# A change to a kernel

A Trainium2 kernel in raw Bass. Each change is traced through the code before it is run; then its result is given, and at the end why.

## The inputs

From the reference program:

~~~python
kernel_name = 'mk_macaron_d2_jaxref_r8_85de09'
~~~

The reference program's inputs, by name, type and shape:

~~~text
L0_attn_in_features: float32 [4, 512, 128]
L0_attn_q_proj_weight: float32 [128, 128]
L0_attn_k_proj_weight: float32 [128, 128]
L0_attn_v_proj_weight: float32 [128, 128]
L0_attn_o_proj_weight: float32 [128, 128]
L0_ffn_gate_w: float32 [16, 128]
L0_ffn_gate_bias: float32 [16]
L0_ffn_Wg: float32 [16, 64, 128]
L0_ffn_Wu: float32 [16, 64, 128]
L0_ffn_Wd: float32 [16, 128, 64]
L0_ffn_Ws_g: float32 [128, 128]
L0_ffn_Ws_u: float32 [128, 128]
L0_ffn_Ws_d: float32 [128, 128]
L1_attn_Wa: float32 [128, 128]
L1_attn_Wx: float32 [128, 128]
L1_attn_ba: float32 [128]
L1_attn_bx: float32 [128]
L1_attn_Lam: float32 [128]
L1_ffn_wg: float32 [128, 8]
L1_ffn_w1: float32 [8, 128, 512]
L1_ffn_b1: float32 [8, 512]
L1_ffn_w2: float32 [8, 512, 128]
L1_ffn_b2: float32 [8, 128]
~~~

## The kernel

This version passes the check below. Parts that the changes do not touch are left out, as marked.

~~~python
from contextlib import ExitStack
import concourse.bass as bass
from concourse import mybir
F32 = mybir.dt.float32
F32R = mybir.dt.float32r
BF16 = mybir.dt.bfloat16
U32 = mybir.dt.uint32
ALU = mybir.AluOpType
ACT = mybir.ActivationFunctionType
X = mybir.AxisListType.X
XY = mybir.AxisListType.XY
P = 128
B, S = 4, 512
TB = S // P
NT = B * TB
E0, I0, G0, TOPG, TOPK = 16, 64, 4, 2, 4
NH, DH = 16, 8
HG = NH // 4
E1, H1 = 8, 512
CAP = B * S // E1
HC = H1 // P
R_TOK, R_GATE, R_MEAN, R_RSTD, ROW = P, P + 1, P + 2, P + 3, P + 4
# ... lines 23 to 31 left out
ST_F0, ST_AT, ST_F1, ST_M0, ST_RG, ST_M1 = range(6)
# ... lines 33 to 36 left out
def build(nc, x_in, wup, wdn, proj, w1, w2, vecs, bias0, b2, consts, out):
    ctx = ExitStack()
    with ctx:
        def sb(name, shape, dt=F32):
            return ctx.enter_context(nc.sbuf_tensor(name, shape, dt))
        def sem(name):
            return ctx.enter_context(nc.semaphore(name))
        xs = sb("xs", [P, NT, ROW])
# ... lines 45 to 48 left out
        xh = [sb(f"xh{i}", [P, S], F32R) for i in range(3)]
        xl = [sb(f"xl{i}", [P, S], F32R) for i in range(3)]
# ... lines 51 to 53 left out
        trib = sb("trib", [P, P], BF16)
        onesb = sb("onesb", [P, P], BF16)
# ... lines 56 to 68 left out
        b0s = sb("b0s", [P, E0])
# ... lines 70 to 74 left out
        sig = sb("sig", [P, TB * E0])
        sfc = sb("sfc", [P, TB * E0])
        msk = sb("msk", [P, TB * E0])
        gt4 = sb("gt4", [P, 6, TB * G0 * 2])
        cmpg = sb("cmpg", [P, TB, G0, 2, G0], BF16)
        cmpe = sb("cmpe", [P, TB, E0, 2, E0], BF16)
        rank = sb("rank", [P, TB * E0])
        tsum = sb("tsum", [P, 3, TB])
        cw = sb("cw", [P, 2, TB, E0])
        qraw = [sb(f"qraw{i}", [P, S], F32R) for i in range(2)]
        qaug = [sb(f"qaug{i}", [P, S], F32R) for i in range(2)]
        qkh = sb("qkh", [P, S], F32R)
        krow = [sb(f"krow{i}", [P, S], F32R) for i in range(2)]
# ... lines 88 to 93 left out
        ots = [pair[:, S * i:S * i + S] for i in range(2)]
        orec = sb("orec", [P, TB, 4])
        oh_, ol_ = sb("oh_", [P, S], F32R), sb("ol_", [P, S], F32R)
        otok = [pair[:, 1024 + S * i:1024 + S * i + S].rearrange("p (t h c) -> p t h c", t=TB, h=NH) for i in range(2)]
        lg, ex, wt, we = (sb(n, [P, 2 * TB, E1]) for n in ("lg", "ex", "wt", "we"))
        t4 = sb("t4", [P, 7, 2 * TB])
        ohb = sb("ohb", [P, NT, E1], BF16)
        idx_s, idx_t = sb("idx_s", [P, NT], U32), sb("idx_t", [P, NT], U32)
        xd = sb("xd", [P, NT, ROW])
        xe = [sil[:, i, 0:CAP].rearrange("p (t d) -> p t d", d=P) for i in range(2)]
        dh, dl = ([x[i][:, 0:CAP] for i in range(2)] for x in (xh, xl))
        hT = [pair[:, 1024 * i:1024 * i + 1024].rearrange("p (c t) -> p c t", c=HC) for i in range(2)]
        eos = [act[:, i, 0:CAP].rearrange("p (t d) -> p t d", d=P) for i in range(2)]
        empty = sb("empty", [P, ROW])
        rr, ii = arena_f[:, 0:2048], arena_f[:, 2048:4096]
        xf = sb("xf", [P, B * S])
        aa = xn[:, :, :].rearrange("p t d -> p (t d)")
        c8, one = sb("c8", [P, 1]), sb("one", [P, 1])
        ps = ctx.enter_context(nc.psum_tensor("ps", [P, 8, 512], F32))
        GU = [ps[:, 2 * i:2 * i + 2, :] for i in range(2)]
        TRB = [ps[:, 4 + i, :] for i in range(2)]
        YB = ps[:, 6, :]
        MB = ps[:, 7, :]
        SL = [ps[:, 2 * i:2 * i + 2, :].rearrange("p a b -> p (a b)") for i in range(3)]
        disp = [nc.dram_tensor(f"disp{m}", (E1 * CAP, ROW), F32, kind="Internal").ap() for m in range(2)]
# ... lines 119 to 124 stand in the diff
        c_cast = sem("c_cast")
        presets = sem("presets")
        pool_own = sem("pool_own")
        w_hi, w_lo = sem("w_hi"), sem("w_lo")
        dve = sem("dve")
        ln_stat, ln_rstd, ln_xn = sem("ln_stat"), sem("ln_rstd"), sem("ln_xn")
        xt_hi, xt_lo = sem("xt_hi"), sem("xt_lo")
        misc, misc_free = sem("misc"), sem("misc_free")
# ... lines 133 to 143 left out
        d_hi, up1, ha, hb, dn1, eo_done = (sem(n) for n in ("d_hi", "up1", "ha", "hb", "dn1", "eo_done"))
        eo_out = [sem(f"eo_out{i}") for i in range(2)]
        gat = [sem(f"gat{b}") for b in range(B)]
# ... lines 147 to 149 left out
        NG, NU, NF = B * HG, 6 * B * HG, 3 * NT
# ... lines 151 to 157 left out
        L0_FRONT = [(0, "S"), (2, "A"), (3, "T"), (5, "R"), (6, "r0"), (7, "r1"), (8, "r2"), (9, "r3"), (10, "r4")]
        L1_FRONT = [(0, "S"), (2, "A"), (3, "T"), (4, "R1"), (5, "m1"), (6, "C"), (7, "m2"), (7, "m3")]
        front("pre", 0, ST_F0, 0, L0_FRONT)
        for b in range(1, B):
            front("f0", 3 * TB * (b - 1), ST_F0, b, L0_FRONT)
        for i in range(-14, NU + 17):
            for name, every, shift, count in (("S", 24, -14, B), ("A", 24, -12, B), ("T", 24, -10, B), ("V", 24, -8, B),
                                              ("M", 6, 7, NG), ("Q", 6, -4, NG), ("K", 6, -3, NG), ("OT", 6, 17, NG),
                                              ("FT", 24, 37, B), ("PO", 24, 40, B)):
                n, rest = divmod(i - shift, every)
                if rest == 0 and 0 <= n < count:
                    if i < 0:
                        put("f0", NF + 2 + i, name, ST_AT, n)
                    elif i < len(STEPS):
                        put("at", i, name, ST_AT, n)
                    else:
                        put("f1", i - len(STEPS), name, ST_AT, n)
        front("at", NU - 2, ST_F1, 0, L0_FRONT[:4] + [(6, "r0"), (7, "r1"), (8, "r2"), (9, "r3"), (10, "r4")])
        for b in range(1, B):
            front("f1", 3 * TB * (b - 1), ST_F1, b, L0_FRONT)
# ... lines 178 to 185 stand in the diff
        def beside(key, i):
            return side.get((key, i), ())
        KEYS = [("pre", 11), ("f0", NF + 3), ("at", len(STEPS)), ("f1", NF + 3), ("m0", 8), ("rg", len(RG_ORDER)), ("m1", 0)]
        nmisc, plan_pe, slots, norms = [], [], [], []
        def use(*op):
            plan_pe.append(op)
            nmisc.append(op)
        for key, count in KEYS:
            for i in range(count):
                for op in beside(key, i):
                    if op[0] == "G":
                        plan_pe.append(op)
                    if op[0] == "S":
                        norms.append(op[1:])
                    if op[0] in ("T", "R", "R1", "C", "V", "Q", "K", "M", "OT", "FT", "PO", "YT"):
                        use(*op)
# ... lines 202 to 208 left out
                if key == "at":
                    if i < NU:
                        slots.append(("P1", i))
                        plan_pe.append(("P1", 0, i))
                    if 0 <= i - 8 < NU:
                        slots.append(("P2", i - 8))
                        plan_pe.append(("P2", 0, i - 8))
# ... lines 216 to 228 stand in the diff
        PRESETS = 1 + 1 + 2 + 2 + 1
        hi_at = {op: i for i, op in enumerate(op for op in nmisc if op[0] in "TQK")}
        block = ctx.enter_context(nc.Block())
# ... lines 232 to 240 stand in the diff
            sp.dma_start(xs[:, 0:TB, 0:P], xv[:, 0:TB, :]).then_inc(in_x, 16)
            sp.dma_start(cst[:, :], consts).then_inc(in_c, 16)
            sp.dma_start(stage[:, 0:W_N], wup).then_inc(in_w, 16)
# ... lines 244 to 246 left out
            sp.dma_start(xs[:, TB:NT, 0:P], xv[:, TB:NT, :]).then_inc(in_xr, 16)
            sp.dma_start(b2s[:, :, :], b2.partition_broadcast(P)).then_inc(in_v, 16)
            sp.wait_ge(presets, PRESETS)
            for m in range(2):
                sp.dma_start(disp[m].rearrange("(t p) d -> p t d", p=P),
                             empty[:, :].unsqueeze(1).broadcast_to([P, NT, ROW])).then_inc(zeroed, 16)
            sp.wait_ge(w_lo, 1)
            sp.dma_start(stage[:, 0:PJ_N], proj).then_inc(in_w, 16)
            def key_rows(g):
                sp.wait_ge(misc_free, at["K", ST_AT, g] + 1)
                if g >= 3:
                    sp.wait_ge(p2_done, 6 * (g - 2))
                for h in range(4):
                    r = slice(32 * h, 32 * h + 32)
# ... lines 261 to 266 left out
            def by_token(dram, b):
                return dram[S * b:S * b + S, :].rearrange("(t p) d -> p t d", p=P)
            for m in range(2):
                for b in range(B):
                    if m == 0:
                        sp.wait_ge(y_read, NT + TB * (b + 1))
                    else:
                        sp.wait_ge(misc_free, at["YT", ST_RG, b] + 1)
                    sp.dma_start(by_token(tok_out[m], b), xs[:, TB * b:TB * b + TB, 0:P]).then_inc(kept, 16)
                for e in range(E1):
                    sp.wait_ge(scat, 16 * NT * (m + 1))
                    n = CAP // P
                    sp.dma_start(xd[:, n * e:n * e + n, :],
                                 disp[m][CAP * e:CAP * e + CAP, :].rearrange("(t p) d -> p t d", p=P)).then_inc(in_xd[e], 16)
                for i in range(2):
                    sp.wait_ge(eo_out[i], 16 * NT // 2 * (m + 1))
                if m == 0:
                    for b in range(B):
                        sp.dma_start(xs[:, TB * b:TB * b + TB, 0:P], by_token(x_mid, b)).then_inc(gat[b], 16)
            sp.wait_ge(kept, 16 * 2 * B)
        @block.gpsimd
        def _(pool):
# ... lines 289 to 291 left out
            pool.memset(empty[:, R_TOK:R_TOK + 1], 2.0 * E1 * CAP).then_inc(presets, 1)
            def power(st, b):
                L = ln[st, b]
                pool.wait_ge(ln_stat, L + 1)
                pool.tensor_tensor(xs[:, TB * b:TB * b + TB, R_RSTD], veps[:, L % 2, :], mhalf[:, :],
                                   ALU.pow).then_inc(ln_rstd, 1)
            def square(b):
                sl = slice(S * b, S * b + S)
                pool.wait_ge(rg_a, b + 1)
                pool.tensor_tensor(rr[:, sl], aa[:, sl], aa[:, sl], ALU.mult).then_inc(rg_a2, 1)
            def weigh(s, i):
# ... lines 303 to 307 left out
                pool.wait_ge(routed, B * s + t // TB + 1)
                a = act[:, n % 3, :].rearrange("p (e i) -> p e i", i=I0)
                c = cw[:, (t // TB) % 2, t % TB, 8 * k:8 * k + 8].unsqueeze(2).broadcast_to([P, 8, I0])
                pool.tensor_tensor(a, a, c, ALU.mult).then_inc(cw_done, 1)
# ... lines 312 to 317 left out
            def dispatch(st, b):
                m = 0 if st == ST_M0 else 1
# ... lines 320 to 322 left out
                tiles = router_tiles(st, b)
                for t in range(tiles.start, tiles.stop):
                    pool.indirect_dma_start(
                        out=disp[m], out_offset=bass.IndirectOffsetOnAxis(ap=idx_s[:, t:t + 1], axis=0),
                        in_=xs[:, t, :], in_offset=None,
                        bounds_check=E1 * CAP - 1, oob_is_err=False).then_inc(scat, 16)
            def collect(m):
                pool.wait_ge(kept, 16 * B * (m + 1))
                for e in range(E1):
                    pool.wait_ge(eo_done, E1 * m + e + 1)
                    pool.wait_ge(eo_idx, E1 * m + e + 1)
                    for t in range(CAP // P):
                        n = CAP // P * e + t
                        pool.indirect_dma_start(
                            out=tok_out[m], out_offset=bass.IndirectOffsetOnAxis(ap=idx_t[:, n:n + 1], axis=0),
                            in_=eos[e % 2][:, t, :], in_offset=None,
# ... lines 339 to 346 stand in the diff
                        square(b)
            for key, count in KEYS:
                for i in range(count):
# ... lines 350 to 354 left out
                if key == "pre":
# ... lines 356 to 362 left out
                    pool.memset(onesb[:, :], 1.0).then_inc(presets, 1)
                if key in ("m0", "m1"):
                    collect(int(key[1]))
        @block.scalar
        def _(sc):
            def split_hi(dst, src, wait, value):
                sc.wait_ge(wait, value)
                sc.copy(dst, src).then_inc(w_hi, 1)
            sc.wait_ge(in_c, 16)
            for d, c in ((identb, C_ID), (maskb, C_MASK), (trib, C_TRI)):
                sc.copy(d[:, :], cst[:, c:c + P]).then_inc(c_cast, 1)
            sc.copy(meb[:, :], cst[:, C_ME:C_ME + 512]).then_inc(c_cast, 1)
            sc.copy(mgb[:, :], cst[:, C_MG:C_MG + 32]).then_inc(c_cast, 1)
            split_hi(wuh[:, :], stage[:, 0:W_N], in_w, 16)
# ... lines 377 to 385 stand in the diff
                sc.wait_ge(misc, at["R", st, b] + 1)
                if b or s:
                    sc.wait_ge(routed, B * s + b)
                sc.activation(sig[:, :], MB[:, 0:TB * E0], ACT.Sigmoid).then_inc(misc_free, 1)
# ... lines 390 to 396 left out
            def evac(s, i):
# ... lines 398 to 402 left out
                sc.copy(actT[:, n % 2, 0:w], TRB[n % 2][:, 0:w]).then_inc(at_done, 1)
# ... lines 404 to 412 left out
            def besides(key, i):
                for name, st, n in beside(key, i):
                    op = (name, st, n)
                    if name == "T":
# ... lines 417 to 419 left out
                    if name == "V":
                        sc.wait_ge(misc, at[op] + 1)
# ... lines 422 to 425 left out
                        sc.copy(va[n % 2][:, :, :, 0:DH],
                                MB.rearrange("p (t h c) -> p t h c", h=NH, c=DH)).then_inc(misc_free, 1)
                    if name == "Q":
                        sc.wait_ge(misc, at[op] + 1)
                        sc.copy(qkh[:, :], MB).then_inc(xt_hi, 1)
                    if name == "K":
                        sc.wait_ge(misc, at[op] + 1)
                        sc.activation(qkh[:, :], MB, ACT.Identity, bias=cst[:, C_KB:C_KB + 1]).then_inc(xt_hi, 1)
                    if name == "FT":
# ... lines 435 to 441 stand in the diff
                        sc.wait_ge(rg_mm, n + 1)
                        for k, dst in ((0, rr), (1, ii)):
                            ins = sc.activation(dst[:, S * n:S * n + S], GU[n % 2][:, k, :], ACT.Sigmoid,
                                                bias=vec[:, V_BA + k:V_BA + k + 1])
                        ins.then_inc(rg_sig, 1)
                    if name == "E":
                        sl = slice(S * n, S * n + S)
                        if n == 0:
                            sc.wait_ge(lam_done, 1)
                            sc.wait_ge(rg_sig, B)
                            sc.wait_ge(misc, at["T", ST_RG, B - 1] + 1)
                        sc.activation(aa[:, sl], rr[:, sl], ACT.Exp, scale=c8[:, 0:1]).then_inc(rg_a, 1)
                    if name == "H":
                        sl = slice(S * n, S * n + S)
                        sc.wait_ge(rg_a2, n + 1)
                        sc.activation(rr[:, sl], rr[:, sl], ACT.Sqrt, bias=one[:, 0:1], scale=-1.0).then_inc(rg_sq, 1)
            def sums(g):
                sc.wait_ge(pv_done, 6 * g + 6)
                if g >= 2:
                    sc.wait_ge(misc, at["OT", ST_AT, g - 2] + 1)
                sc.copy(ots[g % 2], YB).then_inc(pv_read, 1)
            def moe(m):
                def relu(e):
                    n = E1 * m + e
                    sc.wait_ge(up1, n + 1)
                    if n >= 2:
                        sc.wait_ge(dn1, n - 1)
                    for c in range(2):
# ... lines 470 to 481 stand in the diff
                    if key == "at" and i == 8:
                        sc.wait_ge(lam_abs, 1)
                        sc.activation(sp_t[:, 2:3], sp_t[:, 1:2], ACT.Exp, scale=-1.0).then_inc(lam_exp, 1)
                    if key == "f0" and i == 9:
                        split_hi(pjh[:, :], stage[:, 0:PJ_N], in_w, 32)
                    if key == "f1" and i in (20, 23, 26, 29):
                        c = slice(1024 * (i // 3 - 6), 1024 * (i // 3 - 5))
# ... lines 489 to 494 left out
                    if key == "at":
                        if 0 <= i - 8 < NU:
                            exp_unit(i - 8)
                        if i % 6 == 4 and i >= 16:
                            sums(i // 6 - 2)
                if key == "at":
                    sums(NG - 1)
                if key in ("m0", "m1"):
                    moe(int(key[1]))
        @block.vector
        def _(v):
# ... lines 506 to 516 left out
            v.tensor_copy(xs[:, :, R_TOK], cst[:, C_TOK:C_TOK + NT]).then_inc(c_cast, 1)
            def split_lo(dst, src, high, count):
                v.wait_ge(w_hi, count)
                v.tensor_tensor(dst, src, high.bitcast(F32), ALU.subtract).then_inc(w_lo, 1)
            def norm_stats(st, b):
                L = ln[st, b]
                for j in range(TB):
                    did(v.bn_stats(stats[:, L % 2, j, :], xs[:, TB * b + j, 0:P]))
                settle()
# ... lines 526 to 540 stand in the diff
                sl = slice(TB * b, TB * b + TB)
                did(v.scalar_tensor_tensor(xs[:, sl, 0:P], xn[:, sl, :], 0.5, xs[:, sl, 0:P], ALU.mult, ALU.add))
# ... lines 543 to 549 stand in the diff
                did(v.tensor_tensor(cmp[:, :, :, 0, :], other, own, ALU.is_gt))
                did(v.tensor_tensor(cmp[:, :, :, 1, :], other, own, ALU.is_ge))
            def tally(cmp, n, mask, dst, groups):
                flat = cmp.rearrange("p t e a f -> p t (e a f)")
                link(v.tensor_tensor(flat, flat, mask.unsqueeze(1).broadcast_to([P, groups, 2 * n * n]), ALU.mult))
# ... lines 555 to 560 left out
            NE, ng = TB * E0, TB * G0
# ... lines 562 to 564 left out
            t1, t2, t3, gs, grk, gmk = (gt4[:, 2 + n // 2, (n % 2) * ng:(n % 2) * ng + ng] for n in range(6))
            mq = msk[:, :].rearrange("p (g c) -> p g c", c=4)
            r3 = rank[:, :].rearrange("p (t e) -> p t e", e=E0)
            def group_scores(st, b):
                v.wait_ge(misc_free, at["R", st, b] + 1)
                link(v.tensor_tensor(sf.rearrange("p (t e) -> p t e", e=E0), sig[:, :].rearrange("p (t e) -> p t e", e=E0),
                                     b0s[:, :].unsqueeze(1).broadcast_to([P, TB, E0]), ALU.add))
                did(v.tensor_tensor(mx, q[:, :, 0:2], q[:, :, 2:4], ALU.max))
                link(v.tensor_tensor(mn, q[:, :, 0:2], q[:, :, 2:4], ALU.min))
                did(v.tensor_tensor(t1, mx[:, :, 0], mx[:, :, 1], ALU.max))
                did(v.tensor_tensor(t2, mx[:, :, 0], mx[:, :, 1], ALU.min))
                link(v.tensor_tensor(t3, mn[:, :, 0], mn[:, :, 1], ALU.max))
                link(v.tensor_tensor(t2, t2, t3, ALU.max))
                did(v.tensor_tensor(gs, t1, t2, ALU.add))
            def group_mask():
                settle()
                rank_of(cmpg, gs.rearrange("p (t g) -> p t g", g=G0), G0, mgb[:, :], grk, TB)
                link(v.tensor_scalar(gmk, grk, float(TOPG), None, ALU.is_lt))
                did(v.tensor_scalar(t1, gmk, -1.0, BIG, ALU.add, ALU.mult))
                link(v.tensor_tensor(mq, q, gmk.unsqueeze(2).broadcast_to([P, ng, 4]), ALU.mult))
                did(v.tensor_tensor(mq, mq, t1.unsqueeze(2).broadcast_to([P, ng, 4]), ALU.add))
            def weights(st, b):
                nb = (0 if st == ST_F0 else B) + b
                settle()
                link(v.scalar_tensor_tensor(rank[:, :], rank[:, :], float(TOPK), sig[:, :], ALU.is_lt, ALU.mult))
                link(v.tensor_reduce(tsum[:, 0, :], r3, X, ALU.add))
# ... lines 591 to 594 left out
                v.scalar_tensor_tensor(cw[:, b % 2, :, :], r3, 2.5, tsum[:, 2, :].unsqueeze(2).broadcast_to([P, TB, E0]),
                                       ALU.mult, ALU.mult).then_inc(routed, 1)
            def mul(s, i):
# ... lines 598 to 602 left out
                v.tensor_tensor(act[:, n % 3, 0:w], sil[:, n % 2, 0:w], GU[n % 2][:, 1, 0:w], ALU.mult).then_inc(mul_done, 1)
            def add_y(s, t):
                v.wait_ge(dn_done, 3 * NT * s + 3 * t + 3)
                v.scalar_tensor_tensor(xs[:, t, 0:P], YB[:, 0:P], 0.5, xs[:, t, 0:P], ALU.mult, ALU.add).then_inc(y_read, 1)
            def max_unit(i):
# ... lines 608 to 611 left out
                if n == 0 and g >= 2:
                    v.wait_ge(misc, at["M", ST_AT, g - 2] + 1)
                dst = mpad[g % 2][:, q, :].rearrange("p (h c) -> p h c", h=4)[:, h0:h0 + nh, 24]
                v.tensor_reduce(dst, src, X, ALU.max, negate=True).then_inc(max_done, 1)
            def rows(name, g, dst, column):
                v.wait_ge(xt_hi, hi_at[name, ST_AT, g] + 1)
                v.scalar_tensor_tensor(dst, qkh[:, :].bitcast(F32), cst[:, column:column + 1], MB,
                                       ALU.mult, ALU.add).then_inc(misc_free, 1)
            def besides(key, i):
                for name, st, n in beside(key, i):
                    op = (name, st, n)
                    if name == "S":
                        if st == ST_F0 and n == 1:
# ... lines 625 to 632 stand in the diff
                            half_in(st, n)
                    if name == "r0":
                        group_scores(st, n)
                    if name == "r1":
                        group_mask()
                    if name == "r2":
                        settle()
                        compare(cmpe, msk[:, :].rearrange("p (t e) -> p t e", e=E0), E0, TB)
                    if name == "r3":
                        settle()
                        tally(cmpe, E0, meb[:, :], rank[:, :], TB)
# ... lines 644 to 647 left out
                    if name == "m2":
                        gates(st, n)
                    if name == "m3":
                        positions(st, n)
                    if name == "M":
                        v.wait_ge(misc, at[op] + 1)
                        if n >= 2:
                            v.wait_ge(p2_done, 6 * (n - 1))
                        v.tensor_tensor(qaug[n % 2][:, :], qraw[n % 2][:, :].bitcast(F32), MB,
                                        ALU.add).then_inc(misc_free, 1)
# ... lines 658 to 665 left out
                    if name == "OT":
                        v.wait_ge(misc, at[op] + 1)
                        if n % HG == 0 and n >= 2 * HG:
                            v.wait_ge(misc, at["FT", ST_AT, n // HG - 2] + 1)
                        o = MB.rearrange("p (t h c) -> p t h c", t=TB, c=32)
                        link(v.reciprocal(orec[:, :, :], o[:, :, :, DH]))
                        hg = n % HG
                        v.tensor_tensor(otok[(n // HG) % 2][:, :, 4 * hg:4 * hg + 4, :], o[:, :, :, 0:DH],
                                        orec[:, :, :].unsqueeze(3).broadcast_to([P, TB, 4, DH]),
                                        ALU.mult).then_inc(misc_free, 1)
                    if name == "FT":
                        v.wait_ge(o_hi, n + 1)
                        v.tensor_tensor(ol_[:, :], MB, oh_[:, :].bitcast(F32), ALU.subtract).then_inc(misc_free, 1)
# ... lines 679 to 685 stand in the diff
                        v.wait_ge(rg_sig, n + 1)
                        did(v.tensor_tensor(ii[:, sl], ii[:, sl], xf[:, sl], ALU.mult))
                    if name == "H":
                        sl = slice(S * n, S * n + S)
# ... lines 690 to 692 left out
                        link(v.tensor_tensor(ii[:, sl], ii[:, sl], rr[:, sl], ALU.mult))
                        v.tensor_tensor_scan(rr[:, sl], aa[:, sl], ii[:, sl], 0.0, ALU.mult, ALU.add).then_inc(rg_y, 1)
            def settle_xs(st, b):
                if st == ST_AT:
                    v.wait_ge(y_read, TB * (b + 1))
                if st == ST_F1:
                    v.wait_ge(misc_free, at["PO", ST_AT, b] + 1)
                if st == ST_M0:
                    v.wait_ge(y_read, NT + TB * (b + 1))
                if st == ST_RG:
                    v.wait_ge(gat[b], 16)
                if st == ST_M1:
                    v.wait_ge(misc_free, at["YT", ST_RG, b] + 1)
            t_mx, t_sm, t_wm, t_pos, t_base, t_slot, t_off = (t4[:, n, :] for n in range(7))
            def router(st, b):
                bl = router_tiles(st, b)
                w = bl.stop - bl.start
# ... lines 710 to 716 stand in the diff
                v.wait_ge(lg_sub, router_step(st, b) + 1)
                v.engine_nop().then_inc(misc_free, 1)
                ni = cst[:, C_NI8:C_NI8 + E1].unsqueeze(1).broadcast_to(wide)
                link(v.scalar_tensor_tensor(wt[:, 0:w, :], lg[:, 0:w, :], 0.0, ni, ALU.is_ge, ALU.mult))
                link(v.tensor_reduce(t_wm[:, 0:w], wt[:, 0:w, :], X, ALU.max))
                v.tensor_tensor(ohb[:, bl, :], wt[:, 0:w, :], each(t_wm), ALU.is_equal).then_inc(oh_done, 1)
                v.wait_ge(oh_done, router_step(st, b) + 1)
                e256 = cst[:, C_E256:C_E256 + E1].unsqueeze(1).broadcast_to(wide)
                link(v.tensor_tensor(we[:, 0:w, :], ohb[:, bl, :], e256, ALU.mult))
                did(v.tensor_reduce(t_base[:, 0:w], we[:, 0:w, :], X, ALU.add))
            def gates(st, b):
                bl, w, wide, each = router(st, b)
                v.wait_ge(lg_exp, router_step(st, b) + 1)
                link(v.tensor_reduce(t_sm[:, 0:w], ex[:, 0:w, :], X, ALU.add))
                link(v.reciprocal(t_sm[:, 0:w], t_sm[:, 0:w]))
                did(v.tensor_scalar(xs[:, bl, R_GATE], t_sm[:, 0:w], 0.5, None, ALU.mult))
# ... lines 733 to 739 stand in the diff
                did(v.tensor_tensor(t_slot[:, 0:w], t_pos[:, 0:w], t_base[:, 0:w], ALU.add))
                link(v.tensor_scalar(t_off[:, 0:w], t_pos[:, 0:w], float(CAP), 2.0 * E1 * CAP, ALU.is_ge, ALU.mult))
                v.tensor_tensor(idx_s[:, bl], t_off[:, 0:w], t_slot[:, 0:w], ALU.add).then_inc(idx_done, 1)
            def moe(m):
                def relu(e):
                    n = E1 * m + e
                    v.wait_ge(up1, n + 1)
                    if n >= 2:
                        v.wait_ge(dn1, n - 1)
                    for c in range(2, HC):
                        ins = v.tensor_scalar(hT[e % 2][:, c, :], GU[e % 2][:, 1, CAP * (c - 2):CAP * (c - 1)],
                                              vec[:, V_B1 + HC * e + c:V_B1 + HC * e + c + 1], 0.0, ALU.add, ALU.max)
                    ins.then_inc(hb, 1)
                def result(e):
# ... lines 754 to 757 left out
                    for t in range(CAP // P):
                        x = xd[:, CAP // P * e + t, :]
                        ins = v.scalar_tensor_tensor(eos[e % 2][:, t, :], TRB[e % 2][:, P * t:P * t + P],
                                                     x[:, R_GATE:R_MEAN], x[:, 0:P], ALU.mult, ALU.add)
                    ins.then_inc(eo_done, 1)
                def rows_in(e):
                    n = slice(CAP // P * e, CAP // P * (e + 1))
                    v.wait_ge(in_xd[e], 16 * (m + 1))
                    if E1 * m + e >= 2:
                        v.wait_ge(misc, at["XT", m - (e < 2), (e - 2) % E1] + 1)
                    for t in range(CAP // P):
                        x = xd[:, CAP // P * e + t, :]
                        ins = v.tensor_scalar(xe[e % 2][:, t, :], x[:, 0:P], x[:, R_MEAN:R_RSTD], x[:, R_RSTD:ROW],
                                              ALU.subtract, ALU.mult)
                    ins.then_inc(xe_done, 1)
                    v.tensor_copy(idx_t[:, n], xd[:, n, R_TOK]).then_inc(eo_idx, 1)
                    for t in range(CAP // P):
# ... lines 775 to 792 stand in the diff
                v.wait_ge(in_v, 48)
                link(v.tensor_scalar(neg, lam, -1.0, None, ALU.mult))
                v.tensor_tensor(mag, lam, neg, ALU.max).then_inc(lam_abs, 1)
            def softplus():
# ... lines 797 to 799 left out
                link(v.tensor_tensor(z, u, r, ALU.mult))
                link(v.tensor_tensor(z2, z, z, ALU.mult))
                link(v.tensor_scalar(a, z2, 1.0 / 17, 1.0 / 15, ALU.mult, ALU.add))
                for k in (13, 11, 9, 7, 5, 3, 1):
                    link(v.tensor_scalar(a, a, z2, 1.0 / k, ALU.mult, ALU.add))
                link(v.tensor_tensor(a, a, z, ALU.mult))
                link(v.tensor_scalar(q8, neg, 0.0, None, ALU.max))
                link(v.scalar_tensor_tensor(q8, a, 2.0, q8, ALU.mult, ALU.add))
                v.tensor_scalar(c8[:, :], q8, -8.0, None, ALU.mult).then_inc(lam_done, 1)
# ... lines 809 to 817 left out
            for key, count in KEYS[1:]:
                for i in range(count):
# ... lines 820 to 822 left out
                    if key == "f1" and i in (21, 24, 27, 30):
                        n = i // 3 - 7
                        c = slice(1024 * n, 1024 * n + 1024)
# ... lines 826 to 836 left out
                if key in ("m0", "m1"):
                    moe(int(key[1]))
        @block.tensor
        def _(pe):
            def three(dst, ah, al, bh, bl, start=True, stop=True):
                pe.matmul(dst, ah, bh, start=start, stop=False)
                pe.matmul(dst, al, bh, start=False, stop=False)
# ... lines 844 to 857 stand in the diff
                free_bank(("R", st, b))
                for j in range(TB):
                    sl = slice(P * j, P * j + P)
                    ins = three(MB[:, E0 * j:E0 * j + E0], xh[part[st, b]][:, sl], xl[part[st, b]][:, sl],
                                wuh[:, W_GATE:W_N], wul[:, W_GATE:W_N])
                ins.then_inc(misc, 1)
            def up(s, i):
# ... lines 865 to 868 left out
                L = ln[st, b]
                w = 512 if k < 2 else P
                sl = slice(P * j, P * j + P)
# ... lines 872 to 876 left out
                for h in range(2):
                    c = slice(W_UNIT[k] + w * h, W_UNIT[k] + w * h + w)
                    ins = three(GU[n % 2][:, h, 0:w], xh[part[st, b]][:, sl], xl[part[st, b]][:, sl], wuh[:, c], wul[:, c])
                ins.then_inc(up_done, 1)
            def tr(s, i):
# ... lines 882 to 890 left out
                for c in range(4 if k < 2 else 1):
                    ins = pe.transpose(TRB[n % 2][:, P * c:P * c + P], act[:, n % 3, P * c:P * c + P], ident)
# ... lines 893 to 905 left out
            def V(st, b):
                free_bank(("V", st, b))
                for j in range(TB):
                    sl = slice(P * j, P * j + P)
                    ins = three(MB[:, sl], xh[part[st, b]][:, sl], xl[part[st, b]][:, sl], pjh[:, V_OFF:V_OFF + P], pjl[:, V_OFF:V_OFF + P])
                ins.then_inc(misc, 1)
            def QK(name, st, g):
# ... lines 913 to 915 left out
                three(MB, pjh[:, o:o + P], pjl[:, o:o + P], xh[part[st, b]][:, :], xl[part[st, b]][:, :]).then_inc(misc, 1)
            def M(st, g):
# ... lines 918 to 921 left out
                ins.then_inc(misc, 1)
# ... lines 923 to 928 left out
            def P1(_, i):
# ... lines 930 to 935 left out
                if n == 0:
                    pe.wait_ge(misc_free, at["K", ST_AT, g] + 1)
# ... lines 938 to 946 left out
            def P2(_, i):
                g, n = divmod(i, 6)
                k, h0, nh, w = unit_psum(n, False)
                if n == 0:
                    pe.wait_ge(misc_free, at["M", ST_AT, g] + 1)
                dst = slot(("P2", i))
                step = 1024 // nh
                for h in range(nh):
                    ins = pe.matmul(dst[:, step * h:step * h + w], kz[g % 3][:, h0 + h, P * k:P * k + P],
                                    qaug[g % 2][:, S - w:S], start=True, stop=True)
                ins.then_inc(p2_done, 1)
            def PV(_, i):
# ... lines 959 to 963 left out
                if n == 0 and hg == 0:
                    pe.wait_ge(misc_free, at["V", ST_AT, b] + 1)
                pe.wait_ge(tri_done, i + 1)
                for h in range(nh):
                    r = 32 * (h0 + h)
                    ins = pe.matmul(YB[r:r + 32, S - w:S], va[b % 2][:, k, 4 * hg + h0 + h, :],
# ... lines 970 to 972 left out
            def OT(st, g):
                free_bank(("OT", st, g))
                pe.wait_ge(pv_read, g + 1)
                for q in range(TB):
                    ins = pe.transpose(MB[:, P * q:P * q + P], ots[g % 2][:, P * q:P * q + P], ident)
                ins.then_inc(misc, 1)
            def FT(st, b):
                free_bank(("FT", st, b))
                for q in range(TB):
                    ins = pe.transpose(MB[:, P * q:P * q + P],
                                       otok[b % 2][:, q, :, :].rearrange("p h c -> p (h c)"), ident)
                ins.then_inc(misc, 1)
            def PO(st, b):
                free_bank(("PO", st, b))
                o = slice(O_OFF, O_OFF + P)
                for j in range(TB):
                    sl = slice(P * j, P * j + P)
                    ins = three(MB[:, sl], oh_[:, sl], ol_[:, sl], pjh[:, o], pjl[:, o])
                ins.then_inc(misc, 1)
            def R1(st, b):
# ... lines 993 to 1003 stand in the diff
                free_bank(("C", st, b))
# ... lines 1005 to 1015 stand in the diff
            def XT(m, e):
                free_bank(("XT", m, e))
                pe.wait_ge(xe_done, E1 * m + e + 1)
                for t in range(CAP // P):
                    ins = pe.transpose(MB[:, P * t:P * t + P], xe[e % 2][:, t, :], ident)
                ins.then_inc(misc, 1)
            def U1(m, e):
                n = E1 * m + e
                pe.wait_ge(misc_free, at["XT", m, e] + 1)
# ... lines 1025 to 1029 left out
                for c in range(HC):
                    o = slice(H1 * e + P * c, H1 * e + P * c + P)
                    ins = three(GU[e % 2][:, c // 2, CAP * (c % 2):CAP * (c % 2) + CAP], w1h[:, o], w1l[:, o],
                                dh[e % 2][:, :], dl[e % 2][:, :])
                ins.then_inc(up1, 1)
            def D1(m, e):
# ... lines 1036 to 1038 left out
                if n >= 2:
                    pe.wait_ge(eo_done, n - 1)
                if n == 0:
                    pe.wait_ge(in_w2, 16)
                for t in range(CAP // P):
# ... lines 1044 to 1047 left out
            def G(st, b):
                pe.wait_ge(misc_free, at["T", ST_RG, b] + 1)
                if b >= 2:
                    pe.wait_ge(rg_sig, b - 1)
                for k, o in ((0, A_OFF), (1, X_OFF)):
                    ins = three(GU[b % 2][:, k, :], pjh[:, o:o + P], pjl[:, o:o + P], xh[part[st, b]][:, :], xl[part[st, b]][:, :])
                ins.then_inc(rg_mm, 1)
            def YT(st, b):
                free_bank(("YT", ST_RG, b))
# ... lines 1057 to 1063 stand in the diff
                    "FT": FT, "PO": PO, "R1": R1, "C": C, "XT": XT, "U1": U1, "D1": D1, "G": G, "YT": YT}
            for name, st, n in plan_pe:
                if name == "R" and (st, n) == (ST_F0, 0):
                    pe.wait_ge(w_lo, 1)
# ... lines 1068 to 1077 left out
def constants(np):
# ... lines 1079 to 1083 left out
    for n, at in ((E0, C_ME), (G0, C_MG)):
# ... lines 1085 to 1088 left out
    c[:, C_E256:C_E256 + E1] = CAP * np.arange(E1)
# ... lines 1090 to 1095 left out
def kernel(**inputs):
# ... lines 1097 to 1100 left out
    Wg, Wu = (a["L0_ffn_" + k].reshape(E0 * I0, P).T for k in ("Wg", "Wu"))
    half = E0 * I0 // 2
    wup = np.concatenate([Wg[:, :half], Wu[:, :half], Wg[:, half:], Wu[:, half:],
                          a["L0_ffn_Ws_g"].T, a["L0_ffn_Ws_u"].T, a["L0_ffn_gate_w"].T], 1)
    wdn = np.concatenate([a["L0_ffn_Wd"].transpose(0, 2, 1).reshape(E0 * I0, P), a["L0_ffn_Ws_d"].T], 0)
    wdn = wdn.reshape(9, P, P).transpose(1, 0, 2)
    def heads(w):
        w = w.T.reshape(P, NH, 1, DH)
        return np.concatenate([w, w, w, np.zeros_like(w)], 2).reshape(P, NH * 32)
    proj = np.concatenate([heads(a["L0_attn_q_proj_weight"]), heads(a["L0_attn_k_proj_weight"]),
                           a["L0_attn_v_proj_weight"].T, a["L0_attn_o_proj_weight"].T,
                           a["L1_attn_Wa"].T, a["L1_attn_Wx"].T, a["L1_ffn_wg"]], 1)
    w1 = a["L1_ffn_w1"].transpose(1, 0, 2).reshape(P, E1 * H1)
    w2 = a["L1_ffn_w2"].reshape(E1 * HC, P, P).transpose(1, 0, 2)
    vecs = np.concatenate([a["L1_attn_Lam"][:, None], a["L1_attn_ba"][:, None], a["L1_attn_bx"][:, None],
                           a["L1_ffn_b1"].reshape(E1 * HC, P).T], 1)
    laid = dict(x_in=a["L0_attn_in_features"].reshape(B * S, P), wup=wup, wdn=wdn, proj=proj, w1=w1, w2=w2,
# ... lines 1118 to 1128 left out
~~~

## The check

Each version is built for the chip and then run in the instruction-level simulator with its race detector on. The run must end, and the outputs must be finite and agree with the reference within bounds. A version can fail by a data race, a semaphore race, a deadlock, NaN or inf, wrong values, a read of memory that it has not written, or a refusal by the build. The simulator fills memory that was never written with NaN and refuses most reads of bytes that still belong to an earlier tile.

## Change 1, to the kernel above

~~~diff
--- before.py
+++ after.py
@@ -119,6 +119,8 @@
         x_mid = nc.dram_tensor("x_mid", (B * S, P), F32, kind="Internal").ap()
         tok_out = [x_mid, out]
         ident = cst[:, C_ID:C_ID + P]
+        def bank(op):
+            return MB if at[op] < first_rg or op[0] == "XT" else ps[:, 7 - (at[op] - first_rg) % 4, :]
         in_c, in_x, in_w, in_p, in_v = (sem(n) for n in ("in_c", "in_x", "in_w", "in_p", "in_v"))
         in_w1, in_w2, in_xr = sem("in_w1"), sem("in_w2"), sem("in_xr")
         zeroed = sem("zeroed")
@@ -178,8 +180,8 @@
         for b in range(B - 1):
             front("f1", 3 * TB * b + 15, ST_M0, b, L1_FRONT)
         front("m0", 0, ST_M0, B - 1, L1_FRONT)
-        RG_ORDER = ("S0 S1 A0 T0 A1 S2 T1 G0 A2 S3 T2 G1 A3 T3 G2 G3 I0 I1 I2 I3 E0 E1 E2 E3 H0 H1 Y0 H2 Y1 H3 "
-                    "s0 s1 Y2 a0 Y3 t0 a1 s2 t1 s3 r0 m0 a2 t2 c0 n0 p0 a3 t3 r2 m2 c2 n2 p2").split()
+        RG_ORDER = ("S0 S1 A0 A1 S2 T0 T1 S3 G0 A2 A3 T2 G1 T3 G2 G3 I0 I1 I2 I3 E0 E1 E2 E3 H0 H1 Y0 H2 Y1 H3 "
+                    "s0 s1 Y2 Y3 a0 a1 s2 t0 t1 s3 r0 a2 a3 m0 t2 c0 r2 n0 p0 m2 t3 c2 r3 n2 p2 m3 c3 n3 p3").split()
         NAMES = {"Y": "YT", "s": "S", "a": "A", "t": "T", "r": "R1", "m": "m1", "c": "C", "n": "m2", "p": "m3"}
         for i, (name, b) in enumerate(RG_ORDER):
             put("rg", i, NAMES.get(name, name), ST_M1 if name.islower() else ST_RG, int(b))
@@ -216,13 +218,15 @@
                     if i >= 10:
                         plan_pe.append(("PV", 0, i - 10))
             if key in ("m0", "m1"):
-                for e in range(E1 + 1):
-                    if e < E1:
-                        use("XT", int(key[1]), e)
+                for e in range(-1, E1 + 1):
+                    if e + 1 < E1:
+                        use("XT", int(key[1]), e + 1)
+                    if 0 <= e < E1:
                         plan_pe.append(("U1", int(key[1]), e))
-                    if e:
+                    if e >= 1:
                         plan_pe.append(("D1", int(key[1]), e - 1))
         at = {op: i for i, op in enumerate(nmisc)}
+        first_rg = at["T", ST_RG, 0]
         ln = {op: i for i, op in enumerate(norms)}
         part = {op: 2 if op[0] == ST_M0 else op[1] % 2 for op in norms}
         C_CASTS = 5 + 2
@@ -232,9 +236,16 @@
         def tile(st, b, j):
             return xn[:, TB * b + j, :]
         def router_tiles(st, b):
-            return slice(TB * b, TB * b + (TB if st == ST_M0 else 2 * TB))
+            return slice(TB * b, TB * b + (2 * TB if (st, b) == (ST_M1, 0) else TB))
         def router_step(st, b):
-            return b if st == ST_M0 else B + b // 2
+            return b if st == ST_M0 else B + max(b - 1, 0)
+        def norm_apply(engine, st, b):
+            engine.wait_ge(ln_rstd, ln[st, b] + 1)
+            for j in range(TB):
+                x = xs[:, TB * b + j, :]
+                ins = engine.tensor_scalar(tile(st, b, j), x[:, 0:P], x[:, R_MEAN:R_RSTD],
+                                           x[:, R_RSTD:ROW], ALU.subtract, ALU.mult)
+            ins.then_inc(ln_xn, 1)
         @block.sync
         def _(sp):
             xv = x_in.rearrange("(t p) d -> p t d", p=P)
@@ -339,8 +350,10 @@
                             bounds_check=B * S - 1, oob_is_err=False).then_inc(eo_out[e % 2], 16)
             def besides(key, i):
                 for name, st, b in beside(key, i):
-                    if name == "A":
+                    if name == "S":
                         power(st, b)
+                    if name == "A" and st in (ST_RG, ST_M1):
+                        norm_apply(pool, st, b)
                     if name == "m3":
                         dispatch(st, b)
                     if name == "E":
@@ -377,9 +390,10 @@
             def hi(st, b):
                 L = ln[st, b]
                 sc.wait_ge(misc, at["T", st, b] + 1)
-                ins = sc.copy(xh[part[st, b]][:, :], MB)
+                rows_t = bank(("T", st, b))
+                ins = sc.copy(xh[part[st, b]][:, :], rows_t)
                 if st == ST_RG:
-                    ins = sc.copy(xf[:, S * b:S * b + S], MB)
+                    ins = sc.copy(xf[:, S * b:S * b + S], rows_t)
                 ins.then_inc(xt_hi, 1)
             def scores(st, b):
                 s = 0 if st == ST_F0 else 1
@@ -435,7 +449,8 @@
                         sc.wait_ge(misc, at[op] + 1)
                         sc.copy(oh_[:, :], MB).then_inc(o_hi, 1)
                     if name == "m1":
-                        w = TB if st == ST_M0 else 2 * TB
+                        bl = router_tiles(st, n)
+                        w = bl.stop - bl.start
                         sc.wait_ge(lg_sub, router_step(st, n) + 1)
                         sc.activation(ex[:, 0:w, :], lg[:, 0:w, :], ACT.Exp).then_inc(lg_exp, 1)
                     if name == "G":
@@ -470,12 +485,12 @@
                         ins = sc.activation(hT[e % 2][:, c, :], GU[e % 2][:, 0, CAP * c:CAP * c + CAP], ACT.Relu,
                                             bias=vec[:, V_B1 + HC * e + c:V_B1 + HC * e + c + 1])
                     ins.then_inc(ha, 1)
-                for e in range(E1 + 1):
-                    if e < E1:
-                        sc.wait_ge(misc, at["XT", m, e] + 1)
-                        sc.copy(dh[e % 2][:, :], MB[:, 0:CAP]).then_inc(d_hi, 1)
-                    if e:
-                        relu(e - 1)
+                for e in range(-1, E1):
+                    if e + 1 < E1:
+                        sc.wait_ge(misc, at["XT", m, e + 1] + 1)
+                        sc.copy(dh[(e + 1) % 2][:, :], MB[:, 0:CAP]).then_inc(d_hi, 1)
+                    if e >= 0:
+                        relu(e)
             for key, count in KEYS:
                 for i in range(count):
                     besides(key, i)
@@ -526,15 +541,9 @@
                 for j in range(TB):
                     did(v.bn_aggr(xs[:, TB * b + j, R_MEAN:ROW], stats[:, L % 2, j, :]))
                 settle()
+                if L >= 2:
+                    v.wait_ge(ln_rstd, L - 1)
                 v.tensor_scalar(veps[:, L % 2, :], xs[:, TB * b:TB * b + TB, R_RSTD], EPS, None, ALU.add).then_inc(ln_stat, 1)
-            def norm_apply(st, b):
-                L = ln[st, b]
-                v.wait_ge(ln_rstd, L + 1)
-                for j in range(TB):
-                    x = xs[:, TB * b + j, :]
-                    ins = v.tensor_scalar(tile(st, b, j), x[:, 0:P], x[:, R_MEAN:R_MEAN + 1],
-                                          x[:, R_RSTD:ROW], ALU.subtract, ALU.mult)
-                ins.then_inc(ln_xn, 1)
             def half_in(st, b):
                 L = ln[st, b]
                 v.wait_ge(ln_xn, L + 1)
@@ -543,7 +552,8 @@
             def lo(st, b):
                 L = ln[st, b]
                 v.wait_ge(xt_hi, hi_at["T", st, b] + 1)
-                v.tensor_tensor(xl[part[st, b]][:, :], MB, xh[part[st, b]][:, :].bitcast(F32), ALU.subtract).then_inc(misc_free, 1)
+                v.tensor_tensor(xl[part[st, b]][:, :], bank(("T", st, b)), xh[part[st, b]][:, :].bitcast(F32),
+                                ALU.subtract).then_inc(misc_free, 1)
             def compare(cmp, vals, n, groups):
                 other = vals.unsqueeze(2).broadcast_to([P, groups, n, n])
                 own = vals.unsqueeze(3).broadcast_to([P, groups, n, n])
@@ -625,8 +635,8 @@
                             v.wait_ge(in_xr, 16)
                         settle_xs(st, n)
                         norm_stats(st, n)
-                    if name == "A":
-                        norm_apply(st, n)
+                    if name == "A" and st not in (ST_RG, ST_M1):
+                        norm_apply(v, st, n)
                     if name == "T":
                         lo(st, n)
                         if st in (ST_F0, ST_F1):
@@ -679,7 +689,7 @@
                     if name in ("PO", "YT"):
                         v.wait_ge(misc, at[op] + 1)
                         sl = slice(TB * n, TB * n + TB)
-                        v.tensor_tensor(xs[:, sl, 0:P], xs[:, sl, 0:P], MB.rearrange("p (t d) -> p t d", d=P),
+                        v.tensor_tensor(xs[:, sl, 0:P], xs[:, sl, 0:P], bank(op).rearrange("p (t d) -> p t d", d=P),
                                         ALU.add).then_inc(misc_free, 1)
                     if name == "I":
                         sl = slice(S * n, S * n + S)
@@ -710,7 +720,7 @@
                 return bl, w, [P, w, E1], lambda x: x[:, 0:w].unsqueeze(2).broadcast_to([P, w, E1])
             def first_choice(st, b):
                 bl, w, wide, each = router(st, b)
-                logits = MB[:, 0:w * E1].rearrange("p (t e) -> p t e", e=E1)
+                logits = bank(("R1", st, b))[:, 0:w * E1].rearrange("p (t e) -> p t e", e=E1)
                 v.wait_ge(misc, at["R1", st, b] + 1)
                 link(v.tensor_reduce(t_mx[:, 0:w], logits, X, ALU.max))
                 v.tensor_tensor(lg[:, 0:w, :], logits, each(t_mx), ALU.subtract).then_inc(lg_sub, 1)
@@ -733,7 +743,7 @@
             def positions(st, b):
                 bl, w, wide, each = router(st, b)
                 v.wait_ge(misc, at["C", st, b] + 1)
-                before = MB[:, 0:w * E1].rearrange("p (t e) -> p t e", e=E1)
+                before = bank(("C", st, b))[:, 0:w * E1].rearrange("p (t e) -> p t e", e=E1)
                 link(v.tensor_tensor(wt[:, 0:w, :], before, ohb[:, bl, :], ALU.mult))
                 v.engine_nop().then_inc(misc_free, 1)
                 link(v.tensor_reduce(t_pos[:, 0:w], wt[:, 0:w, :], X, ALU.add))
@@ -775,18 +785,19 @@
                         x = xd[:, CAP // P * e + t, :]
                         did(v.scalar_tensor_tensor(x[:, 0:P], b2s[:, e, :], x[:, R_GATE:R_MEAN], x[:, 0:P],
                                                    ALU.mult, ALU.add))
+                rows_in(0)
                 for e in range(-1, E1 + 2):
-                    if 0 <= e < E1:
-                        v.wait_ge(d_hi, E1 * m + e + 1)
-                        v.tensor_tensor(dl[e % 2][:, :], MB[:, 0:CAP], dh[e % 2][:, :].bitcast(F32),
+                    if e + 1 < E1:
+                        v.wait_ge(d_hi, E1 * m + e + 2)
+                        v.tensor_tensor(dl[(e + 1) % 2][:, :], MB[:, 0:CAP], dh[(e + 1) % 2][:, :].bitcast(F32),
                                         ALU.subtract).then_inc(misc_free, 1)
-                    if e + 1 < E1:
-                        rows_in(e + 1)
-                    if 1 <= e <= E1:
-                        relu(e - 1)
+                    if e + 2 < E1:
+                        rows_in(e + 2)
                     if e >= 2:
                         settle()
                         result(e - 2)
+                    if 0 <= e < E1:
+                        relu(e)
             neg, mag, u, r, z, z2, a, q8 = (sp_t[:, n:n + 1] for n in range(8))
             lam = vec[:, V_LAM:V_LAM + 1]
             def magnitude():
@@ -844,14 +855,18 @@
                 return pe.matmul(dst, ah, bl, start=False, stop=stop)
             def free_bank(op):
                 k = at[op]
-                if k:
+                if k == first_rg:
+                    pe.wait_ge(eo_done, E1)
+                if k >= first_rg + 4 and op[0] != "XT":
+                    pe.wait_ge(misc_free, k - 3)
+                elif k:
                     pe.wait_ge(misc_free, k)
             def T(st, b):
                 L = ln[st, b]
                 free_bank(("T", st, b))
                 pe.wait_ge(ln_xn, L + 1)
                 for j in range(TB):
-                    ins = pe.transpose(MB[:, P * j:P * j + P], tile(st, b, j), ident)
+                    ins = pe.transpose(bank(("T", st, b))[:, P * j:P * j + P], tile(st, b, j), ident)
                 ins.then_inc(misc, 1)
             def R(st, b):
                 L = ln[st, b]
@@ -993,11 +1008,12 @@
                 L = ln[st, b]
                 free_bank(("R1", st, b))
                 tiles = router_tiles(st, b)
+                pe.wait_ge(misc_free, at["T", st, tiles.stop // TB - 1] + 1)
                 for t in range(tiles.start, tiles.stop):
                     n = part[st, t // TB]
                     sl = slice(P * (t % TB), P * (t % TB) + P)
                     o = E1 * (t - tiles.start)
-                    ins = three(MB[:, o:o + E1], xh[n][:, sl], xl[n][:, sl],
+                    ins = three(bank(("R1", st, b))[:, o:o + E1], xh[n][:, sl], xl[n][:, sl],
                                 pjh[:, G_OFF:G_OFF + E1], pjl[:, G_OFF:G_OFF + E1])
                 ins.then_inc(misc, 1)
             def C(st, b):
@@ -1005,11 +1021,12 @@
                 pe.wait_ge(oh_done, router_step(st, b) + 1)
                 tiles = router_tiles(st, b)
                 w = tiles.stop - tiles.start
-                pe.matmul(MB[:, 0:w * E1], trib[:, :], ohb[:, tiles, :].rearrange("p t e -> p (t e)"),
+                sums = bank(("C", st, b))
+                pe.matmul(sums[:, 0:w * E1], trib[:, :], ohb[:, tiles, :].rearrange("p t e -> p (t e)"),
                           start=True, stop=False)
                 for t in range(tiles.stop - 1):
                     first = max(t + 1 - tiles.start, 0)
-                    ins = pe.matmul(MB[:, first * E1:w * E1], onesb[:, :],
+                    ins = pe.matmul(sums[:, first * E1:w * E1], onesb[:, :],
                                     ohb[:, t, :].unsqueeze(1).broadcast_to([P, w - first, E1]),
                                     start=False, stop=(t == tiles.stop - 2))
                 ins.then_inc(misc, 1)
@@ -1057,7 +1074,7 @@
                 pe.wait_ge(rg_y, b + 1)
                 for j in range(TB):
                     c = S * b + P * j
-                    ins = pe.transpose(MB[:, P * j:P * j + P], rr[:, c:c + P], ident)
+                    ins = pe.transpose(bank(("YT", st, b))[:, P * j:P * j + P], rr[:, c:c + P], ident)
                 ins.then_inc(misc, 1)
             pe.wait_ge(in_c, 16)
             STEP = {"T": T, "R": R, "up": up, "tr": tr, "y": y, "V": V, "M": M, "P1": P1, "P2": P2, "PV": PV, "OT": OT,
~~~

### Trace

1. Hunks in order.
 - `bank(op)`: bank 7 before `first_rg` and for XT, otherwise bank `7-(k-first_rg)%4`, i.e. 7, 6, 5, 4.
 - `RG_ORDER` is permuted, and M1 gets routers for b = 0, 2, 3.
 - The MoE PE plan issues XT one expert earlier. `first_rg` is defined.
 - `router_tiles` and `router_step` give M1 spans of 8, 4, 4 tiles. A shared `norm_apply` takes an engine.
 - Pool: `power` moves from A to S; `norm_apply` for RG and M1.
 - Scalar: `hi` reads `bank`, the m1 width follows the span, the MoE loop is shifted.
 - Vector: a `ln_rstd` wait before `veps`, local `norm_apply` removed, bank reads in `lo`, YT, `first_choice` and `positions`, MoE loop reordered.
 - PE: `free_bank` rules; T, R1, C and YT write `bank`; R1 gains a wait.

2. Does `misc_free` still count frees in plan order, now that four may be open? The tail is `s0 s1 Y2 Y3 a0 a1 s2 t0 t1 s3 r0 a2 a3 m0 t2 c0 r2 n0 p0 m2 t3 c2 r3 n2 p2 m3 c3 n3 p3`. PE uses: Y2 Y3 t0 t1 r0 t2 c0 r2 t3 c2 r3 c3. Vector frees r through m and c through p: Y2 Y3 t0 t1 m0 t2 p0 m2 t3 p2 m3 p3. The sequences match, and every free from `first_rg` on comes from Vector. The earlier part, T0 T1 T2 T3 Y0 Y1, matches too. A count of k-3 therefore means that op k-4, the last holder of the same bank, is freed.

3. Entry to the rotation. Op `first_rg` takes bank 7 after `eo_done >= 8` and `misc_free >= k`. The next three take banks 6, 5, 4 with `misc_free >= k`. Banks 4 and 5 were `TRB`, read by `result`; eight `eo_done` cover them. Bank 6 was `YB`, read by `add_y`, long finished. G stays in banks 0 to 3. The Trainium skill says that two engines on one bank and quadrant collide even at different addresses, so exclusion must be per bank. Here each bank goes PE, then (for T) Scalar to `xt_hi`, then Vector to `misc_free`.

4. Exit to m1: D1 writes `TRB` while rg results may sit in banks 4 and 5? XT fails the first test and takes `elif k: pe.wait_ge(misc_free, k)`, so XT(1,0) waits for all frees, c3's included, before any D1.

5. Operand buffers in RG and M1. `part` is b%2. T2 overwrites `xh[0]`, read by G0: PE order T0 T1 G0 T2, and the skill says matmuls complete in program order, so `misc` from T2 covers G0. G1 precedes T3. In M1, r0 reads both halves and precedes t2; r2 precedes nothing that writes `xh[0]` until XT. R1 waits `misc_free` for T index `tiles.stop // TB - 1`: 8//4-1 = 1 for r0, 2 for r2, 3 for r3. This added wait is necessary now that `free_bank` is looser.

6. Router counts. Steps are 0..3 for M0, then 4 (b=0), 5 (b=2), 6 (b=3), matching one increment each of `lg_sub`, `lg_exp`, `oh_done`. Tiles scattered: 8+4+4 = 16 = NT, so `scat` reaches 16*NT*(m+1). C for b=2 runs t = 0..10 with first = max(t-7,0), last 3 of w=4; legal. `lg`, `ex`, `wt` are single, but n0 and p0 precede m2, and n0 waits `lg_exp`. The waits inside `dispatch` are among the lines left out.

7. `norm_apply` on Pool. Operands are SBUF fp32, no PSUM; R_MEAN comes from Vector before `ln_stat`, which `power` has awaited on Pool; R_RSTD is awaited by `ln_rstd`. The skill warns that Pool cores are not ordered across partitions; the wait on `ln_rstd` closes that. `xn` aliases `aa`: can a0 overwrite `aa` while the scan reads it? s0 waits `misc_free` for YT0, YT0 waits `rg_y >= 1` from the scan; a0 follows s0's `ln_stat` and `power`. For b=3, s3 comes after Y3. RG's `E` writes `aa` only after `misc` of T3. For RG A0, the last PE reads of `xn` in M0 finished before the M0 `misc` that Vector awaited.

8. `power` at S. `veps[:, L % 2]`: L=2 waits `ln_rstd >= 1`, so power 0 has read slot 0; L=3 waits 2. Could Pool stall at S while Vector needs a later Pool step? Vector's S needs `y_read`, `gat` or YT frees, all from earlier positions. Example: M0 for b at f1 position 12b+15 needs tile 4b+3, unit 12b+11. In rg, S0 S1 A0 A1 S2 puts each A after its S, and Vector does not wait on `ln_xn` there. No cycle appears in the printed positions.

9. MoE loop. PE: XT0; XT1 U0; XT2 U1 D0; XT3 U2 D1; ... U7 D6; D7. Vector: rows 0; dl0 rows 1; dl1 rows 2 relu 0; dl2 rows 3 relu 1; dl3 rows 4 result 0 relu 2; ... dl7 result 4 relu 6; result 5 relu 7; result 6; result 7. Scalar: hi 0; hi 1 relu 0; hi 2 relu 1.
 - hi 2 overwrites `dh[0]`: XT2 follows U0 on PE, so `misc` of XT2 covers U0's reads. The same holds for `dl`.
 - dl2 waits `d_hi` 3, which needs `xe_done` 3 from rows 2, issued before; XT2 needs the free of XT1 by dl1, also before.
 - dl3 sits behind D0 on PE; D0 consumes relu 0, issued on both engines earlier.
 - D2 waits `eo_done >= 1`: result 0 comes in trip e=2, before relu 2. relu 2 waits `dn1 >= 1`: D0 precedes U2.
 - Last: D7 waits `eo_done >= 6`, result 5 in trip 7, while result 6 waits for D6. No cycle.
 - rows 2 overwrites `xe[0]` after `misc` of XT0. `settle()` still precedes `result`.

10. `ln_xn` now has two incrementing engines. Vector's last one is M0's; Pool's first follows `gat`, itself behind the whole of m0, so the counts do not mix.

11. No fault has surfaced in the printed lines. The riskiest access is the rotating bank write by T, R1, C and YT; `pe.wait_ge(misc_free, k - 3)`, with Vector's frees in plan order, closes it. The unprinted waits in `dispatch`, U1 and D1 leave a remainder of doubt. The forecast is that the version passes.

Verdict before the run: it passes the check (chance of passing: 80 in 100).

### Result

The version passed the check.

## Why change 1 passed

A near version failed with a data race:

~~~text
RaceCondition: Single-core race (core 0)
READ(xh0) without proper synchronization with prior op WRITE(xh0) which is Activation instruction #433, but this READ is only synchronized with Activation instructions through #432.
Prior Instruction I-2102 : ACT TensorCopy wait:S[misc]>=125 out=[dt.float32r@xh0_set:[[512, 128], [1, 512]]] in=[dt.float32@ps_set+3584:[[4096, 128], [1, 512]]]  update:S[xt_hi]++1
[cut]
~~~

From that version to this one:

~~~diff
--- before.py
+++ after.py
@@ -1009,4 +1009,5 @@
                 free_bank(("R1", st, b))
                 tiles = router_tiles(st, b)
+                pe.wait_ge(misc_free, at["T", st, tiles.stop // TB - 1] + 1)
                 for t in range(tiles.start, tiles.stop):
                     n = part[st, t // TB]
~~~

The likeliest break is an R1 operand, not the bank. R1 reads `xh` and `xl`, written by ACT and Vector from T's bank. Under the old `free_bank`, R1 waited `misc_free` for every earlier use, so both writes had landed. With `pe.wait_ge(misc_free, k - 3)`, only the fourth use back is known to be freed.

Counted from the plan, `first_rg` is 116, and `T` of M1 block 0 is use 124, in bank 7. This fits the message: `wait:S[misc]>=125` and `ps_set+3584`, which is 7*512. The M1 router for blocks 0 and 1 is use 126. Its `free_bank` gives only `misc_free` 123, so use 122 is freed, while `xh0` is complete only at `xt_hi`. The message says the read is ordered through Activation #432 and not #433, the copy into `xh0`. The part shown does not print the reader; the one line that separates the failing version from the passing one stands in R1, so the reader is that R1 matmul.

The added line waits for `at["T", ST_M1, 1] + 1`, that is 126. `lo` gives this free after waiting `xt_hi`, so `xh` and `xl` of blocks 0 and 1 are both written. The rule, that an operand which relied on the bank wait must still be covered by some wait once the bank wait loosens, comes from the code; the message shows the breach. Silicon: not run.

On a chip. No chip run of this version is shown, and a pass in the simulator leaves that open.

The trace in hindsight. Step 5 decided it: it computed the T indices 1, 2 and 3 for the three M1 routers and called the added wait "necessary now that `free_bank` is looser", which the near run confirms. Step 11 ranked the rotating bank write above it, yet both are closed by printed lines. Step 8's list of what Vector's S waits for is incomplete: `settle_xs` also waits for the PO free in F1, which Vector itself gives, so its conclusion stands. Step 2's place of R1's free, step 6's `dispatch` and step 9's `result` and U1/D1 waits rest partly on left-out lines; the pass settles those for the simulator only.

To carry over. When a bank-free wait is loosened to let several banks rotate, check each matmul that relied on the old wait for its SBUF operands, and find the wait that now covers the engine copies writing them.
